# A change to a kernel

A Trainium2 kernel in raw Bass. Each change is traced through the code before it is run; then its result is given, and at the end why.

## The inputs

From the reference program:

~~~python
kernel_name = 'mk_adj_preln_d1_adj_r2_df2ebb'
_drawn_inputs = setup_inputs
def setup_inputs(seed: int=0):
    np.random.seed(seed)
    _w = jnp.asarray
    def _rec_inputs():
        import jax
        import jax.numpy as jnp
        _gk = jax.random.key(seed)
        x = -0.0001538 + 1 * jax.random.normal(jax.random.fold_in(_gk, 1), (32, 256, 384), jnp.float32)
        _a = jax.random.bernoulli(jax.random.fold_in(_gk, 2), 0.0625, (32, 256, 256))
        _a = jnp.logical_or(_a, jnp.eye(256, dtype=bool))
        adj = _a
        return (x, adj)
    x, adj = _rec_inputs()
    def _L0_gnn_setup():
        import jax, jax.numpy as jnp
        import numpy as np
        B, S, H = (4, 1024, 384)
        NUM_HEADS = 6
        HEAD_SIZE = H // NUM_HEADS
        NEG = -9000000000000000.0
        def _heads(x):
            b, s, _ = x.shape
            return x.reshape(b, s, NUM_HEADS, HEAD_SIZE).transpose(0, 2, 1, 3)
        key = jax.random.key(seed)
        ks = jax.random.split(key, 10)
        seq_inputs = jax.random.normal(ks[0], (B, S, H), dtype=jnp.float32)
        gm = jax.random.randint(ks[1], (B, S, S), 0, 2) > 0
        graph_mask = gm | jnp.eye(S, dtype=bool)[None]
        sc = 1.0 / np.sqrt(H)
        Wq = jax.random.normal(ks[2], (H, H), dtype=jnp.float32) * sc
        bq = jnp.zeros((H,), dtype=jnp.float32)
        Wk = jax.random.normal(ks[3], (H, H), dtype=jnp.float32) * sc
        bk = jnp.zeros((H,), dtype=jnp.float32)
        Wv = jax.random.normal(ks[4], (H, H), dtype=jnp.float32) * sc
        bv = jnp.zeros((H,), dtype=jnp.float32)
        Wf = jax.random.normal(ks[5], (H, H), dtype=jnp.float32) * sc
        bf = jnp.zeros((H,), dtype=jnp.float32)
        return {'seq_inputs': seq_inputs, 'Wq': Wq, 'bq': bq, 'Wk': Wk, 'bk': bk, 'Wv': Wv, 'bv': bv, 'Wf': Wf, 'bf': bf, 'graph_mask': graph_mask}
    _L0_gnn_all = _L0_gnn_setup()
    _L0_gnn_in = {k: v for k, v in _L0_gnn_all.items() if k in ('Wq', 'bq', 'Wk', 'bk', 'Wv', 'bv', 'Wf', 'bf')}
    del _L0_gnn_all
    return {'x': x, 'adj': adj, 'L0_gnn_Wq': _L0_gnn_in['Wq'], 'L0_gnn_bq': _L0_gnn_in['bq'], 'L0_gnn_Wk': _L0_gnn_in['Wk'], 'L0_gnn_bk': _L0_gnn_in['bk'], 'L0_gnn_Wv': _L0_gnn_in['Wv'], 'L0_gnn_bv': _L0_gnn_in['bv'], 'L0_gnn_Wf': _L0_gnn_in['Wf'], 'L0_gnn_bf': _L0_gnn_in['bf']}
def setup_inputs(seed=0):
    import zlib
    import numpy as np
    out = dict(_drawn_inputs(seed))
    spreads = {'L0_gnn_bq': (0.0, 0.8),
     'L0_gnn_bk': (0.0, 0.8),
     'L0_gnn_bv': (0.0, 0.1),
     'L0_gnn_bf': (0.0, 0.1)}
    factors = {}
    for name, (base, spread) in spreads.items():
        noise = np.random.default_rng([zlib.crc32(name.encode()), seed]).standard_normal(out[name].shape)
        drawn = base * np.exp(spread * noise) if base else spread * noise
        out[name] = jnp.asarray(drawn.astype(out[name].dtype))
    for name, factor in factors.items():
        out[name] = (out[name] * factor).astype(out[name].dtype)
    return out
~~~

## The kernel

This version passes the check below. Parts that the changes do not touch are left out, as marked.

~~~python
import math
from contextlib import ExitStack
import concourse.bass as bass
from concourse import mybir
F32 = mybir.dt.float32
F16 = mybir.dt.float16
I32 = mybir.dt.int32
# ... lines 8 to 14 stand in the diff
NEG = -9000000000000000.0
H_SCALE = 2.0 ** 10
P_SCALE = 2.0 ** 14
P_RAISE = math.log(P_SCALE)
PE_UNITS = (0, 3)
# ... lines 20 to 27 stand in the diff
    B, S, H = x.shape
    D = H // HEADS
    C = H // P
    QT = S // P
    V1 = D + 1
# ... lines 33 to 35 left out
    assert D * 2 == P and QT == 2 and C == 3 and B % 2 == 0
    ctx = ExitStack()
    with ctx:
        def sb(name, shape, dt):
            return ctx.enter_context(nc.sbuf_tensor(name, shape, dt))
        def bank(name):
            return ctx.enter_context(nc.psum_tensor(name, [P, 512], F32))
        def sem(name):
            return ctx.enter_context(nc.semaphore(name))
        w_raw = sb("w_raw", [P, 4, C, H], F32)
        w_hi = sb("w_hi", [P, 4, C, H], F16)
        w_lo = sb("w_lo", [P, 4, C, H], F16)
        qk_bias = sb("qk_bias", [P, 2, C], F32)
        qk_bias_s = sb("qk_bias_s", [P, 2, C], F32)
        bv_col = sb("bv_col", [P, C], F32)
        bv_wide = sb("bv_wide", [P, C, P], F32)
        bf_row = sb("bf_row", [1, H], F32)
        ones_row = sb("ones_row", [1, P], F32)
        bf_full = sb("bf_full", [P, H], F32)
        zeros = sb("zeros", [P, P], F32)
# ... lines 56 to 68 stand in the diff
        qkv_ratio = sb("qkv_ratio", [P, 3], F32)
        logit_product = sb("logit_product", [P, 2], F32)
        logit_unscale = sb("logit_unscale", [P, 1], F32)
        mask_scale = sb("mask_scale", [P, 1], F32)
        out_unscale = sb("out_unscale", [P, 1], F32)
        x_in = [sb(f"x_in{p}", [P, QT, H], F32) for p in range(RING)]
        adj_in = [sb(f"adj_in{p}", [P, QT, S], adj.dtype) for p in range(2)]
        residual = [sb(f"residual{p}", [P, QT, H], F32) for p in range(RING)]
# ... lines 77 to 82 left out
        normed = sb("normed", [P, QT, H], F32)
# ... lines 84 to 89 left out
        v_lo = [sb(f"v_lo{p}", [P, QT, HEADS, D], F16) for p in range(2)]
# ... lines 91 to 97 left out
        context = [sb(f"context{t}", [P, HEADS, D], F32) for t in range(QT)]
        ct_hi = [sb(f"ct_hi{t}", [P, C, P], F16) for t in range(QT)]
        ct_lo = [sb(f"ct_lo{t}", [P, C, P], F16) for t in range(QT)]
        result = [sb(f"result{t}", [P, H], F32) for t in range(QT)]
        score_bank = [bank("scores0"), bank("scores1")]
        pt_bank = bank("probs_t")
        ctx_bank = bank("ctx")
        ring = [bank(f"ring{n}") for n in range(4)]
        R_HT = ring[0:2]
        R_QK = [ring[0], ring[3], ring[2]]
        R_V = [ring[3], ring[2]]
        R_CT = [ring[1], ring[0]]
        R_OUT = [ring[1], ring[3]]
        ctx_ps = ctx_bank[:, 0:HEADS * V1].rearrange("p (h d) -> p h d", h=HEADS)
        w_in = [sem(f"w_in{n}") for n in range(4)]
        small_in = sem("small_in")
        x_loaded = [sem(f"x_loaded{p}") for p in range(RING)]
        adj_loaded = [sem(f"adj_loaded{p}") for p in range(2)]
        heads_placed = [sem(f"heads_placed{j}") for j in range(C)]
        p_placed = [sem(f"p_placed{u}") for u in range(UNITS)]
        out_stored = [sem(f"out_stored{t}") for t in range(QT)]
        zeros_placed = sem("zeros_placed")
# ... lines 120 to 129 stand in the diff
        bf_ready = sem("bf_ready")
        ones_ready = sem("ones_ready")
        passed = sem("passed")
        moments = sem("moments")
# ... lines 134 to 136 left out
        mask_ready = sem("mask_ready")
# ... lines 138 to 147 left out
        v_lo_ready = sem("v_lo_ready")
# ... lines 149 to 165 left out
        class Batch:
            def __init__(self, i, k):
                self.i, self.k, self.parity, self.slot = i, k, k % 2, k % RING
            def __add__(self, n):
                return Batch(self.i, self.k + n)
            def exists(self):
                return not isinstance(self.i, int) or 0 <= self.k < B
            def index(self):
                return self.i * RING + self.k
            def count(self, per, extra=0):
                assert isinstance(self.i, int) or self.k * per + extra > 0
                return self.i * (RING * per) + (self.k * per + extra)
            def dma_count(self, buffers):
                return self.i * (16 * RING // buffers) + (self.k // buffers + 1) * 16
        def wait(eng, s, value):
            if not isinstance(value, int) or value > 0:
                eng.wait_ge(s, value)
        FIRST_IN_LOOP = 3
        TURNS = (B - 8) // RING
        assert B % RING == 0 and TURNS > 0
# ... lines 186 to 196 stand in the diff
                    cycle(Batch(i, FIRST_IN_LOOP + n))
            for k in range(FIRST_IN_LOOP + RING * TURNS, B + 2):
                cycle(Batch(0, k))
        def nth_dma(u):
# ... lines 201 to 213 left out
        def _(sp):
            def load_x(b):
                sp.dma_start(x_in[b.slot][:], x_v[b.index()]).then_inc(x_loaded[b.slot], 16)
            def load_adj(b):
                sp.dma_start(adj_in[b.parity][:], adj_v[b.index()]).then_inc(adj_loaded[b.parity], 16)
            def store(b, t):
                wait(sp, result_ready, b.count(2, t + 1))
                alone(sp)
                sp.dma_start(out_v[b.index(), t], result[t][:]).then_inc(out_stored[t], 16)
            def place_heads(b, j):
                wait(sp, qk_hi_ready, b.count(C, j + 1))
                wait(sp, qk_lo_ready, b.count(C, j + 1))
                alone(sp)
                for a in range(2):
                    own = slice(D * a, D * a + D)
                    other = slice(D - D * a, 2 * D - D * a)
                    dst, src = heads[b.parity][:, 2 * j + a], split[j]
                    sp.dma_start(dst[own], src[own, 1:4]).then_inc(heads_placed[j], 16)
                    sp.dma_start(dst[other, 0:2], src[own, 0:3:2]).then_inc(heads_placed[j], 16)
            def transpose_probs(b, u):
                if u in PE_UNITS:
                    return
                wait(sp, p_lo_ready, b.count(len(DMA_UNITS), nth_dma(u)))
                alone(sp)
                sp.dma_start_transpose(p_cols[u][:].rearrange("p w a s q -> p (w a s) q"),
# ... lines 239 to 260 stand in the diff
                    place_heads(b, 2)
                if before:
                    transpose_probs(b + -1, 4)
                if (b + -2).exists():
# ... lines 265 to 267 left out
                if here:
                    transpose_probs(b, 0)
                if (b + -2).exists():
                    store(b + -2, 1)
                if here and (b + 4).exists():
                    wait(sp, residual_ready, b.count(2, 2))
                    alone(sp)
                    load_x(b + 4)
                if here:
                    transpose_probs(b, 1)
                if front:
                    place_heads(b + 1, 0)
                if here:
                    transpose_probs(b, 2)
                if front:
                    place_heads(b + 1, 1)
                if (b + 3).exists() and front:
                    wait(sp, mask_ready, (b + 1).count(2, 2))
# ... lines 286 to 290 left out
            for t in range(QT):
                sp.wait_ge(out_stored[t], 16 * (B + 1))
        @block.gpsimd
        def _(pool):
            def normalise(b):
                wait(pool, var_ready, b.count(2, 2))
                pool.tensor_tensor(rstd[:], var_s[:], half[:], ALU.pow).then_inc(rstd_ready, 1)
                pool.wait_ge(rstd_ready, b.count(1, 1))
                wait(pool, ht_ready, b.count(2, 0))
                alone(pool)
                for t in range(QT):
                    pool.tensor_scalar(normed[:, t], x_in[b.slot][:, t], neg_mean[:, t:t + 1],
                                       rstd[:, t:t + 1], ALU.add, ALU.mult).then_inc(norm_ready, 1)
            def make_mask(b):
                wait(pool, adj_loaded[b.parity], b.dma_count(2))
                wait(pool, logits_ready, (b + -1).count(2 * UNITS, 0))
                alone(pool)
                for t in range(QT):
                    pool.tensor_scalar(mask[b.parity][:, t], adj_in[b.parity][:, t], -1.0,
                                       mask_scale[:, 0:1], ALU.add, ALU.mult).then_inc(mask_ready, 1)
            def split_lo(b, j):
                wait(pool, qk_hi_ready, b.count(C, j + 1))
                pool.tensor_tensor(split[j][:, 0:4:3, :], qk32[j][:], split[j][:, 1:3, :],
                                   ALU.subtract).then_inc(qk_lo_ready, 1)
            def add_bias(b):
                wait(pool, x_loaded[b.slot], b.dma_count(RING))
                if (b + -RING).exists():
                    wait(pool, result_ready, (b + -RING).count(2, 2))
                for t in range(QT):
                    pool.tensor_tensor(residual[b.slot][:, t], x_in[b.slot][:, t], bf_full[:],
                                       ALU.add).then_inc(residual_ready, 1)
# ... lines 322 to 327 left out
            pool.memset(ident[:], 0.0).then_inc(pool_const, 1)
            pool.memset(half[:], -0.5).then_inc(pool_const, 1)
            pool.memset(ones_row[:], 1.0).then_inc(pool_const, 1)
            pool.memset(p_raise[:], P_RAISE).then_inc(pool_const, 1)
            pool.wait_ge(pool_const, 4)
# ... lines 333 to 344 stand in the diff
                    normalise(b + 2)
                if here:
                    probs_lo(b, 0)
                if front:
                    make_mask(b + 1)
                if here:
                    probs_lo(b, 1)
                if front:
                    split_lo(b + 1, 0)
                if here:
# ... lines 355 to 364 stand in the diff
                    add_bias(b + 1)
                if here:
                    probs_lo(b, 4)
                if front:
                    split_lo(b + 1, 2)
            cycles(pool, cycle)
        @block.scalar
        def _(act):
            def exps(b, u):
                if u < 3:
                    if (b + -1).exists():
# ... lines 376 to 383 left out
                for a in range(2):
                    act.activation(probs[u % 3][:, a], logits[u % 3][:, a], ACT.Exp,
                                   bias=raised[u % 3][:, a:a + 1], scale=-1.0).then_inc(probs_ready, 1)
            def probs_hi(b, u):
                if u in PE_UNITS:
                    wait(act, pt_ready, b.count(len(PE_UNITS), nth_pe(u)))
                    act.activation(p_cols[u][:, 0].rearrange("p a s q -> p (a s q)"), pt_bank[:],
                                   ACT.Copy).then_inc(pt_hi_ready, 1)
                    return
                wait(act, probs_ready, b.count(2 * UNITS, 2 * u + 2))
                act.activation(p_rows[u][:, 0], probs[u % 3][:], ACT.Copy).then_inc(p_hi_ready, 1)
            def h_hi_part(b):
                for n, (c0, c1, src) in enumerate(((0, 2, R_HT[0]), (2, 3, R_HT[1]))):
                    wait(act, ht_ready, b.count(2, n + 1))
                    act.activation(h_hi[b.parity][:, c0:c1].rearrange("p c s -> p (c s)"),
                                   src[:, 0:(c1 - c0) * S], ACT.Relu).then_inc(h_hi_ready, 1)
            def qk_full(b, j):
                wait(act, qk_ready, b.count(C, j + 1))
                for n in range(2):
                    act.activation(qk32[j][:, n], R_QK[j][:, n * S:(n + 1) * S], ACT.Identity,
                                   bias=qk_bias_s[:, n, j:j + 1], scale=qkv_ratio[:, n:n + 1])\
                       .then_inc(qk32_ready, 1)
            def v_hi_part(b, t):
                wait(act, v_ready, b.count(2, t + 1))
                act.activation(v_hi[b.parity][:, t, :, 0:D], R_V[t][:, 0:H].rearrange("p (h d) -> p h d", d=D),
                               ACT.Copy, scale=qkv_ratio[:, 2:3]).then_inc(v_hi_ready, 1)
            def context_hi(b, t):
                wait(act, ct_ready, b.count(2, t + 1))
                act.activation(ct_hi[t][:].rearrange("p c q -> p (c q)"), R_CT[t][:, 0:H],
                               ACT.Copy).then_inc(ct_hi_ready, 1)
# ... lines 414 to 442 stand in the diff
                    probs_hi(b, 0)
                if front:
                    qk_full(b + 1, 0)
                if here:
# ... lines 447 to 449 left out
                if here:
                    exps(b, 2)
                if front:
                    qk_full(b + 1, 1)
# ... lines 454 to 467 stand in the diff
                    context_hi(b + -1, 1)
                if here:
                    exps(b, 5)
                if front:
                    v_hi_part(b + 1, 0)
            cycles(act, cycle)
        @block.vector
        def _(dve):
            chain = [0]
            def step(*instructions):
                for i in instructions:
                    i.then_inc(dve_chain, 1)
                chain[0] += len(instructions)
                dve.wait_ge(dve_chain, chain[0])
            def mask_and_max(b, u):
                t, j = u // C, u % C
                wait(dve, scores_ready, b.count(UNITS, u + 1))
                if u == 0:
                    wait(dve, mask_ready, b.count(2, 2))
                wait(dve, probs_ready, b.count(2 * UNITS, 2 * u - 4))
                alone(dve)
                for a in range(2):
                    dve.tensor_tensor_reduce(
                        out=logits[u % 3][:, a], in0=score_bank[u % 2][:, a * S:(a + 1) * S],
                        in1=mask[b.parity][:, t], scale=logit_unscale[:, 0:1], scalar=FAR,
                        op0=ALU.add, op1=ALU.min, accum_out=least[u % 3][:, a:a + 1]).then_inc(logits_ready, 1)
# ... lines 494 to 507 left out
            def qk_hi_part(b, j):
                wait(dve, qk32_ready, b.count(2 * C, 2 * j + 2))
                dve.tensor_copy(split[j][:, 1:3], qk32[j][:]).then_inc(qk_hi_ready, 1)
            def v_lo_part(b, t):
                wait(dve, v_hi_ready, b.count(2, t + 1))
                dve.scalar_tensor_tensor(
                    out=v_lo[b.parity][:, t], in0=R_V[t][:, 0:H].rearrange("p (h d) -> p h d", d=D),
                    scalar=qkv_ratio[:, 2:3], in1=v_hi[b.parity][:, t, :, 0:D],
                    op0=ALU.mult, op1=ALU.subtract).then_inc(v_lo_ready, 1)
            def divide(b, t):
                wait(dve, ctx_ready, b.count(UNITS, C * (t + 1)))
                dve.reciprocal(inv_sum[t][:], ctx_ps[:, :, D]).then_inc(inv_ready, 1)
                dve.wait_ge(inv_ready, b.count(2, t + 1))
                dve.tensor_tensor(context[t][:], ctx_ps[:, :, 0:D],
                                  inv_sum[t][:].unsqueeze(2).to_broadcast([P, HEADS, D]),
                                  ALU.mult).then_inc(context_ready, 1)
# ... lines 524 to 528 left out
            def finish(b, t):
# ... lines 530 to 532 left out
                dve.scalar_tensor_tensor(out=result[t][:], in0=R_OUT[t][:, 0:H], scalar=out_unscale[:, 0:1],
                                         in1=residual[b.slot][:, t], op0=ALU.mult,
                                         op1=ALU.add).then_inc(result_ready, 1)
            def layer_stats(b, parts):
                if 0 in parts:
                    wait(dve, x_loaded[b.slot], b.dma_count(RING))
                for t in parts:
                    dve.bn_stats(out=stats[:, t], in_=x_in[b.slot][:, t]).then_inc(moments, 1)
                if 1 not in parts:
                    return
                for t in range(QT):
                    dve.wait_ge(moments, b.count(4, t + 1))
                    alone(dve)
                    dve.bn_aggr(out=mean_var[:, t], in_=stats[:, t]).then_inc(moments, 1)
                dve.wait_ge(moments, b.count(4, 4))
                wait(dve, norm_ready, b.count(2, 0))
                dve.tensor_scalar(var_s[:], mean_var[:, :, 1], EPS, H_SCALE ** -2, ALU.add,
                                  ALU.mult).then_inc(var_ready, 1)
                dve.tensor_scalar(neg_mean[:], mean_var[:, :, 0], -1.0, None,
                                  ALU.mult).then_inc(var_ready, 1)
            def weight_peak(n, out):
# ... lines 554 to 565 stand in the diff
                    out=w_lo[:, n, :, cols], in0=w_raw[:, n, :, cols], scalar=w_scale(n),
                    in1=w_hi[:, n, :, cols], op0=ALU.mult, op1=ALU.subtract).then_inc(w_lo_ready, 1)
# ... lines 568 to 638 stand in the diff
                    qk_hi_part(b + 1, 0)
                if here:
# ... lines 641 to 648 stand in the diff
                    divide(b + -1, 1)
                if front:
# ... lines 651 to 663 stand in the diff
                    layer_stats(b + 3, (1,))
# ... lines 665 to 671 stand in the diff
                    finish(b + -1, 0)
                    context_lo(b + -1, 1)
                if front:
                    v_lo_part(b + 1, 0)
            cycles(dve, cycle)
        @block.tensor
        def _(pe):
            def three(out_ap, a_hi, a_lo, m_hi, m_lo, first, last):
                pe.matmul(out_ap, a_hi, m_hi, start=first, stop=False)
                pe.matmul(out_ap, a_hi, m_lo, start=False, stop=False)
                return pe.matmul(out_ap, a_lo, m_hi, start=False, stop=last)
            def transpose_h(b):
                for t in range(QT):
                    wait(pe, norm_ready, b.count(2, t + 1))
                for n, (c0, c1, dst) in enumerate(((0, 2, R_HT[0]), (2, 3, R_HT[1]))):
                    if (b + -3).exists():
# ... lines 688 to 691 left out
                    for c in range(c0, c1):
                        for t in range(QT):
                            o = (c - c0) * S + t * P
                            mm = pe.transpose(dst[:, o:o + P], normed[:, t, c * P:(c + 1) * P], ident[:])
                    mm.then_inc(ht_ready, 1)
            def project_qk(b, j, parts=(0, 1)):
                if j == 0:
# ... lines 699 to 709 stand in the diff
                                   h_hi[b.parity][:, c], h_lo[b.parity][:, c], c == 0, c == C - 1)
                if 1 in parts:
# ... lines 712 to 718 stand in the diff
                for c in chunks:
                    tok = slice(t * P, (t + 1) * P)
                    mm = three(R_V[t][:, 0:H], h_hi[b.parity][:, c, tok], h_lo[b.parity][:, c, tok],
                               w_hi[:, 2, c], w_lo[:, 2, c], c == 0, c == C - 1)
                if C - 1 in chunks:
                    mm.then_inc(v_ready, 1)
            def scores(b, u):
# ... lines 726 to 729 left out
                for a in range(2):
# ... lines 731 to 734 left out
                    mm = pe.matmul(o, q, h[:, 2], start=False, stop=True)
                mm.then_inc(scores_ready, 1)
            def transpose_probs(b, u):
                wait(pe, pt_lo_ready, b.count(len(PE_UNITS), nth_pe(u) - 1))
                for a in range(2):
                    wait(pe, probs_ready, b.count(2 * UNITS, 2 * u + a + 1))
                    for s in range(QT):
                        o = (a * QT + s) * P
                        mm = pe.transpose(pt_bank[:, o:o + P], probs[u % 3][:, a, s * P:(s + 1) * P], ident[:])
                mm.then_inc(pt_ready, 1)
            def apply_probs(b, u):
# ... lines 746 to 750 left out
                if u == 0:
                    wait(pe, v_lo_ready, b.count(2, 2))
                if j == 0:
                    wait(pe, context_ready, b.count(2, t))
                for a in range(2):
                    h = 2 * j + a
                    for s in range(QT):
# ... lines 758 to 760 left out
                        pe.matmul(ctx_ps[:, h, 0:D], hi, vl, start=False, stop=False)
                        mm = pe.matmul(ctx_ps[:, h], lo, vh, start=False, stop=(s == QT - 1))
                mm.then_inc(ctx_ready, 1)
            def transpose_context(b, t):
                wait(pe, context_ready, b.count(2, t + 1))
                if t == 0 and (b + -1).exists():
                    wait(pe, result_ready, (b + -1).count(2, 1))
                if t == 1 and (b + 2).exists():
                    wait(pe, qk32_ready, (b + 2).count(2 * C, 2))
                for c in range(C):
                    mm = pe.transpose(R_CT[t][:, c * P:(c + 1) * P],
                                      context[t][:, 2 * c:2 * c + 2].rearrange("p h d -> p (h d)"), ident[:])
                mm.then_inc(ct_ready, 1)
            def project_out(b, t):
                wait(pe, ct_lo_ready, b.count(2, t + 1))
                if t == 1 and (b + 2).exists():
                    wait(pe, v_lo_ready, (b + 2).count(2, 1))
                for c in range(C):
                    mm = three(R_OUT[t][:, 0:H], ct_hi[t][:, c], ct_lo[t][:, c],
                               w_hi[:, 3, c], w_lo[:, 3, c], c == 0, c == C - 1)
                mm.then_inc(out_ready, 1)
# ... lines 782 to 789 stand in the diff
            pe.wait_ge(w_in[3], 16)
# ... lines 791 to 799 stand in the diff
                    if u < LAG:
                        if before:
                            apply_probs(b + -1, UNITS - LAG + u)
                    elif here:
                        apply_probs(b, u - LAG)
# ... lines 805 to 812 stand in the diff
                if front:
                    project_qk(b + 1, 0)
                attend(2)
                if before:
# ... lines 817 to 822 stand in the diff
                if b.k == 0:
                    pe.wait_ge(bf_ready, 1)
                attend(4)
                if b.k == 1:
                    pe.wait_ge(w_lo_ready, 10)
                if before:
                    project_out(b + -1, 0)
                if front:
                    project_v(b + 1, 0, (0,))
                attend(5)
                if before:
                    transpose_context(b + -1, 1)
                if front:
                    project_v(b + 1, 0, (1, 2))
                    project_v(b + 1, 1)
# ... lines 838 to 856 left out
~~~

## The check

Each version is built for the chip and then run in the instruction-level simulator with its race detector on. The run must end, and the outputs must be finite and agree with the reference within bounds. A version can fail by a data race, a semaphore race, a deadlock, NaN or inf, wrong values, a read of memory that it has not written, or a refusal by the build. The simulator fills memory that was never written with NaN and refuses most reads of bytes that still belong to an earlier tile. The race detector takes semaphore waits and drains, with what follows from them, as order. Queue order serves between TensorE's matmuls and transposes, except in the row-tile case below; on another engine it does not order a compute instruction's write after an earlier compute instruction's read, whatever the distance. It also counts as data races, when nothing orders them, two engines on one PSUM bank and 32-partition quadrant, reads included; two matmuls from different row tiles of one tiling mode into one bank and quadrant; and two Pool instructions in which different Q7 cores both read or both write the same 16 partitions, the cores being counted from each operand's start partition. A wait on an engine's compute instruction covers its earlier compute instructions. Most reads of SBUF or PSUM bytes last written under another tensor's name are refused, padding included.

## Change 1, to the kernel above

~~~diff
--- before.py
+++ after.py
@@ -8,7 +8,6 @@
 ALU = mybir.AluOpType
 ACT = mybir.ActivationFunctionType
 AX_X = mybir.AxisListType.X
-ALL_MAX = bass.bass_isa.ReduceOp.max
 P = 128
 HEADS = 6
 EPS = 1e-5
@@ -20,8 +19,10 @@
 TOP = 2.0 ** 14
 LEAST = 2.0 ** -60
 LEAST_QK = 2.0 ** -10
+W_COL = (0, 1, 4)
 EXPONENT = 0x7F800000
 WARM_UPS = 22
+WARM_UPS_MORE = 14
 FAR = 3.0e38
 RING = 4
 def gnn_attention(nc, x, adj, Wq, bq, Wk, bk, Wv, bv, Wf, bf, out):
@@ -56,13 +57,11 @@
         ident = sb("ident", [P, P], F32)
         half = sb("half", [P, QT], F32)
         p_raise = sb("p_raise", [P, 1], F32)
-        qkv_peak = sb("qkv_peak", [P, 6], F32)
-        qkv_peak_all = sb("qkv_peak_all", [P, 6], F32)
+        peak = sb("peak", [P, 6], F32)
+        peak_all = sb("peak_all", [P, 6], F32)
         qkv_bound = sb("qkv_bound", [P, 6], F32)
         qkv_scale = sb("qkv_scale", [P, 6], F32)
         qkv_unscale = sb("qkv_unscale", [P, 6], F32)
-        f_peak = sb("f_peak", [P, 1], F32)
-        f_peak_all = sb("f_peak_all", [P, 1], F32)
         f_bound = sb("f_bound", [P, 1], F32)
         f_scale = sb("f_scale", [P, 1], F32)
         f_unscale = sb("f_unscale", [P, 1], F32)
@@ -120,10 +119,13 @@
         dve_chain = sem("dve_chain")
         pool_const = sem("pool_const")
         peak_ready = sem("peak_ready")
+        peaks_spread = sem("peaks_spread")
         peaks_joined = sem("peaks_joined")
+        pool_chain = sem("pool_chain")
         scales_ready = sem("scales_ready")
         factors_ready = sem("factors_ready")
         wide_ready = sem("wide_ready")
+        table_loaded = sem("table_loaded")
         w_hi_ready = sem("w_hi_ready")
         w_lo_ready = sem("w_lo_ready")
         bias_ps_ready = sem("bias_ps_ready")
@@ -186,11 +188,11 @@
         def pair(j):
             return slice(j * P, (j + 1) * P)
         def w_scale(n):
-            return f_scale[:, 0:1] if n == 3 else qkv_scale[:, n:n + 1]
+            return f_scale[:, 0:1] if n == 3 else qkv_scale[:, W_COL[n]:W_COL[n] + 1]
         def alone(eng):
             eng.sem_inc(passed, 1)
         def cycles(eng, cycle):
-            for k in range(-1, FIRST_IN_LOOP):
+            for k in range(FIRST_IN_LOOP):
                 cycle(Batch(0, k))
             with eng.Fori(0, TURNS) as i:
                 for n in range(RING):
@@ -239,22 +241,19 @@
                                        p_rows[u][:].rearrange("p w a k -> p (w a k)")).then_inc(p_placed[u], 16)
             def load_w(n, W):
                 sp.dma_start(w_raw[:, n], W.rearrange("(c p) n -> p c n", p=P)).then_inc(w_in[n], 16)
-            def load_column(dst, src):
-                sp.dma_start(dst, src.rearrange("(c p) -> p c", p=P),
-                             allow_slow_non_contiguous=True).then_inc(small_in, 16)
             load_x(Batch(0, 0))
             load_w(0, Wq)
             load_w(1, Wk)
-            load_column(qk_bias[:, 0], bq)
-            load_column(qk_bias[:, 1], bk)
-            load_column(bv_col[:], bv)
-            sp.dma_start(bf_row[:], bf.rearrange("(a n) -> a n", a=1)).then_inc(small_in, 16)
             load_w(2, Wv)
             load_w(3, Wf)
             load_adj(Batch(0, 0))
             for k in range(1, RING):
                 load_x(Batch(0, k))
             load_adj(Batch(0, 1))
+            place_heads(Batch(0, 0), 0)
+            place_heads(Batch(0, 0), 1)
+            sp.wait_ge(mask_ready, 2)
+            load_adj(Batch(0, 2))
             def cycle(b):
                 here, before, front = b.exists(), (b + -1).exists(), (b + 1).exists()
                 if here:
@@ -333,12 +332,36 @@
             pool.affine_select(out=ident[:], in_=ident[:], compare_op=ALU.not_equal, fill=1.0, base=0,
                                pattern=[[-1, P]], channel_multiplier=1).then_inc(pool_const, 1)
             normalise(Batch(0, 0))
-            pool.wait_ge(peak_ready, 6)
-            pool.partition_all_reduce(qkv_peak_all[:], qkv_peak[:], P, ALL_MAX).then_inc(peaks_joined, 1)
-            pool.wait_ge(factors_ready, 2)
+            def chained(count):
+                pool.wait_ge(pool_chain, count)
+            pool.wait_ge(small_in, 64)
+            pool.wait_ge(scales_ready, 1)
+            pool.tensor_tensor(qkv_ratio[:, 0:2], qkv_scale[:, 2:4], qkv_unscale[:, 0:2],
+                               ALU.mult).then_inc(pool_chain, 1)
+            pool.tensor_tensor(logit_product[:, 0:1], qkv_unscale[:, 2:3], qkv_unscale[:, 3:4],
+                               ALU.mult).then_inc(pool_chain, 1)
+            pool.tensor_tensor(logit_product[:, 1:2], qkv_scale[:, 2:3], qkv_scale[:, 3:4],
+                               ALU.mult).then_inc(pool_chain, 1)
+            for n in range(2):
+                pool.tensor_scalar(qk_bias_s[:, n], qk_bias[:, n], qkv_scale[:, 2 + n:3 + n], None,
+                                   ALU.mult).then_inc(factors_ready, 1)
+            chained(3)
+            pool.tensor_scalar(qkv_ratio[:, 0:2], qkv_ratio[:, 0:2], 1.0 / H_SCALE, None,
+                               ALU.mult).then_inc(factors_ready, 1)
+            pool.tensor_scalar(logit_unscale[:], logit_product[:, 0:1], -1.0 / D ** 0.5, None,
+                               ALU.mult).then_inc(factors_ready, 1)
+            pool.tensor_scalar(mask_scale[:], logit_product[:, 1:2], -NEG * D ** 0.5, None,
+                               ALU.mult).then_inc(factors_ready, 1)
+            pool.wait_ge(factors_ready, 5)
+            make_mask(Batch(0, 0))
+            split_lo(Batch(0, 0), 0)
+            normalise(Batch(0, 1))
+            split_lo(Batch(0, 0), 1)
+            split_lo(Batch(0, 0), 2)
+            pool.wait_ge(bf_ready, 1)
+            add_bias(Batch(0, 0))
             def cycle(b):
                 here, before, front = b.exists(), (b + -1).exists(), (b + 1).exists()
-                first = b.k == -1
                 if before:
                     probs_lo(b + -1, 5)
                 if (b + 2).exists():
@@ -355,10 +378,6 @@
                     probs_lo(b, 2)
                 if front:
                     split_lo(b + 1, 1)
-                    if first:
-                        pool.wait_ge(peak_ready, 7)
-                        pool.partition_all_reduce(f_peak_all[:], f_peak[:], P, ALL_MAX).then_inc(peaks_joined, 1)
-                        pool.wait_ge(bf_ready, 1)
                 if here:
                     probs_lo(b, 3)
                 if front:
@@ -414,29 +433,44 @@
             def weights_hi(n, cols=slice(0, H)):
                 act.activation(w_hi[:, n, :, cols], w_raw[:, n, :, cols], ACT.Copy,
                                scale=w_scale(n)).then_inc(w_hi_ready, 1)
+            def load_column(dst, src):
+                act.dma_start(dst, src.rearrange("(c p) -> p c", p=P),
+                              allow_slow_non_contiguous=True).then_inc(small_in, 16)
+            load_column(qk_bias[:, 0], bq)
+            load_column(qk_bias[:, 1], bk)
+            load_column(bv_col[:], bv)
+            act.dma_start(bf_row[:], bf.rearrange("(a n) -> a n", a=1)).then_inc(small_in, 16)
             act.wait_ge(dve_chain, 1)
+            act.wait_ge(pool_const, 5)
+            act.activation(bv_wide[:, 0], zeros[:], ACT.Exp).then_inc(table_loaded, 1)
+            act.wait_ge(table_loaded, 1)
+            h_hi_part(Batch(0, 0))
+            act.wait_ge(scales_ready, 1)
+            for j in range(C):
+                for n in range(2):
+                    weights_hi(n, pair(j))
+            act.wait_ge(factors_ready, 5)
+            qk_full(Batch(0, 0), 0)
             act.wait_ge(small_in, 64)
-            act.wait_ge(pool_const, 5)
             for c in range(C):
                 act.activation(bv_wide[:, c], zeros[:], ACT.Identity,
                                bias=bv_col[:, c:c + 1]).then_inc(wide_ready, 1)
-            h_hi_part(Batch(0, 0))
-            act.wait_ge(scales_ready, 1)
-            for j in range(C):
-                if j == C - 1:
-                    weights_hi(2)
-                for n in range(2):
-                    weights_hi(n, pair(j))
-            act.wait_ge(factors_ready, 2)
+            qk_full(Batch(0, 0), 1)
+            qk_full(Batch(0, 0), 2)
+            act.wait_ge(bias_ps_ready, 1)
+            act.activation(bf_full[:], ctx_bank[:, 0:H], ACT.Copy).then_inc(bf_ready, 1)
+            act.wait_ge(scales_ready, 2)
+            weights_hi(2)
             def cycle(b):
                 here, before, front = b.exists(), (b + -1).exists(), (b + 1).exists()
-                first = b.k == -1
                 if before:
                     probs_hi(b + -1, 5)
-                if front and not first:
+                if front:
                     h_hi_part(b + 1)
                 if here:
                     exps(b, 0)
+                if b.k == 0:
+                    v_hi_part(b, 0)
                 if here:
                     v_hi_part(b, 1)
                     exps(b, 1)
@@ -454,14 +488,14 @@
                 if here:
                     probs_hi(b, 2)
                     exps(b, 3)
-                if b.k == 0:
-                    act.wait_ge(scales_ready, 2)
-                    weights_hi(3)
                 if front:
                     qk_full(b + 1, 2)
                 if here:
                     exps(b, 4)
                     probs_hi(b, 3)
+                if b.k == 0:
+                    act.wait_ge(scales_ready, 3)
+                    weights_hi(3)
                 if here:
                     probs_hi(b, 4)
                 if before:
@@ -554,12 +588,18 @@
                 dve.wait_ge(w_in[n], 16)
                 dve.tensor_reduce(out, w_raw[:, n].rearrange("p c n -> p (c n)"), AX_X, ALU.max,
                                   apply_absolute_value=True).then_inc(peak_ready, 1)
-            def powers(bounds, scales, unscales, nth):
-                step(dve.tensor_scalar(bounds[:].bitcast(I32), bounds[:].bitcast(I32), EXPONENT, None,
+            def powers(cols, bounds, scales, unscales, nth):
+                step(dve.tensor_scalar(bounds[:, cols].bitcast(I32), bounds[:, cols].bitcast(I32), EXPONENT, None,
                                        ALU.bitwise_and))
-                step(dve.tensor_scalar(unscales[:], bounds[:], 1.0 / TOP, None, ALU.mult))
-                dve.reciprocal(scales[:], unscales[:]).then_inc(scales_ready, 1)
+                step(dve.tensor_scalar(unscales[:, cols], bounds[:, cols], 1.0 / TOP, None, ALU.mult))
+                dve.reciprocal(scales[:, cols], unscales[:, cols]).then_inc(scales_ready, 1)
                 dve.wait_ge(scales_ready, nth)
+            def join_peaks(spread, cols, nth):
+                dve.wait_ge(peaks_spread, nth)
+                n = cols.stop - cols.start
+                dve.tensor_reduce(peak_all[:, cols], spread[:, 0:n * P].rearrange("p (n q) -> p n q", n=n), AX_X,
+                                  ALU.max).then_inc(peaks_joined, 1)
+                dve.wait_ge(peaks_joined, nth)
             def weights_lo(n, nth, cols=slice(0, H)):
                 dve.wait_ge(w_hi_ready, nth)
                 dve.scalar_tensor_tensor(
@@ -568,71 +608,64 @@
             for t in range(QT):
                 dve.sem_inc(out_stored[t], 16)
             step(dve.memset(zeros[:], 0.0))
-            dve.memset(qkv_peak[:, 5:6], 0.0).then_inc(peak_ready, 1)
             for p in range(2):
                 dve.memset(v_hi[p][:, :, :, D:V1], 1.0).then_inc(ones_ready, 1)
                 for a in range(2):
                     other = slice(D - D * a, 2 * D - D * a)
                     dve.memset(heads[p][other, a:HEADS:2, 2], 0.0).then_inc(zeros_placed, 1)
             layer_stats(Batch(0, 0), (0, 1))
-            weight_peak(0, qkv_peak[:, 0:1])
-            weight_peak(1, qkv_peak[:, 1:2])
+            weight_peak(0, peak[:, 0:1])
+            weight_peak(1, peak[:, 1:2])
             dve.wait_ge(small_in, 64)
             for n in range(2):
-                dve.tensor_reduce(qkv_peak[:, 3 + n:4 + n], qk_bias[:, n], AX_X, ALU.max,
+                dve.tensor_reduce(peak[:, 2 + n:3 + n], qk_bias[:, n], AX_X, ALU.max,
                                   apply_absolute_value=True).then_inc(peak_ready, 1)
-            weight_peak(2, qkv_peak[:, 2:3])
+            join_peaks(pt_bank, slice(0, 4), 1)
+            step(dve.tensor_scalar(qkv_bound[:, 0:2], peak_all[:, 0:2], LEAST, None, ALU.max),
+                 dve.scalar_tensor_tensor(out=qkv_bound[:, 2:4], in0=peak_all[:, 0:2], scalar=float(H),
+                                          in1=peak_all[:, 2:4], op0=ALU.mult, op1=ALU.add))
+            step(dve.tensor_scalar(qkv_bound[:, 2:4], qkv_bound[:, 2:4], LEAST_QK, None, ALU.max))
+            powers(slice(0, 4), qkv_bound, qkv_scale, qkv_unscale, 1)
             h_lo_part(Batch(0, 0))
-            dve.wait_ge(peaks_joined, 1)
-            step(dve.tensor_scalar(qkv_bound[:, 0:3], qkv_peak_all[:, 0:3], LEAST, None, ALU.max),
-                 dve.scalar_tensor_tensor(out=qkv_bound[:, 3:6], in0=qkv_peak_all[:, 0:3], scalar=float(H),
-                                          in1=qkv_peak_all[:, 3:6], op0=ALU.mult, op1=ALU.add))
-            step(dve.tensor_scalar(qkv_bound[:, 3:5], qkv_bound[:, 3:5], LEAST_QK, None, ALU.max),
-                 dve.tensor_scalar(qkv_bound[:, 5:6], qkv_bound[:, 5:6], LEAST, None, ALU.max))
-            powers(qkv_bound, qkv_scale, qkv_unscale, 1)
-            weights_lo(0, 1, pair(0))
-            weights_lo(1, 2, pair(0))
-            step(dve.scalar_tensor_tensor(out=qkv_ratio[:], in0=qkv_scale[:, 3:6], scalar=1.0 / H_SCALE,
-                                          in1=qkv_unscale[:, 0:3], op0=ALU.mult, op1=ALU.mult),
-                 dve.tensor_tensor(logit_product[:, 0:1], qkv_unscale[:, 3:4], qkv_unscale[:, 4:5], ALU.mult),
-                 dve.tensor_tensor(logit_product[:, 1:2], qkv_scale[:, 3:4], qkv_scale[:, 4:5], ALU.mult),
-                 dve.tensor_scalar(qk_bias_s[:, 0], qk_bias[:, 0], qkv_scale[:, 3:4], None, ALU.mult),
-                 dve.tensor_scalar(qk_bias_s[:, 1], qk_bias[:, 1], qkv_scale[:, 4:5], None, ALU.mult))
-            dve.tensor_scalar(logit_unscale[:], logit_product[:, 0:1], -1.0 / D ** 0.5, None,
-                              ALU.mult).then_inc(factors_ready, 1)
-            dve.tensor_scalar(mask_scale[:], logit_product[:, 1:2], -NEG * D ** 0.5, None,
-                              ALU.mult).then_inc(factors_ready, 1)
-            dve.wait_ge(factors_ready, 2)
+            for j in range(C):
+                for n in range(2):
+                    weights_lo(n, 2 * j + n + 1, pair(j))
+            qk_hi_part(Batch(0, 0), 0)
+            layer_stats(Batch(0, 1), (0, 1))
+            qk_hi_part(Batch(0, 0), 1)
+            weight_peak(2, peak[:, 4:5])
+            qk_hi_part(Batch(0, 0), 2)
+            join_peaks(pt_bank, slice(4, 5), 2)
+            step(dve.tensor_scalar(qkv_bound[:, 4:5], peak_all[:, 4:5], LEAST, None, ALU.max),
+                 dve.tensor_scalar(qkv_bound[:, 5:6], peak_all[:, 4:5], float(H), LEAST, ALU.mult, ALU.max))
+            powers(slice(4, 6), qkv_bound, qkv_scale, qkv_unscale, 2)
+            step(dve.scalar_tensor_tensor(out=qkv_ratio[:, 2:3], in0=qkv_scale[:, 5:6], scalar=1.0 / H_SCALE,
+                                          in1=qkv_unscale[:, 4:5], op0=ALU.mult, op1=ALU.mult))
+            weights_lo(2, 7)
             def scale_output():
-                dve.wait_ge(peaks_joined, 2)
-                step(dve.tensor_scalar(f_bound[:], f_peak_all[:], LEAST, None, ALU.max))
-                powers(f_bound, f_scale, f_unscale, 2)
+                join_peaks(ring[1], slice(5, 6), 3)
+                step(dve.tensor_scalar(f_bound[:], peak_all[:, 5:6], LEAST, None, ALU.max))
+                powers(slice(0, 1), f_bound, f_scale, f_unscale, 3)
                 step(dve.tensor_tensor(out_unscale[:], qkv_unscale[:, 5:6], f_unscale[:], ALU.mult))
             def cycle(b):
                 here, before, front = b.exists(), (b + -1).exists(), (b + 1).exists()
-                first = b.k == -1
                 if here:
                     mask_and_max(b, 0)
                 if before:
                     divide(b + -1, 0)
-                if front and not first:
+                if front:
                     h_lo_part(b + 1)
-                if first:
-                    weights_lo(0, 3, pair(1))
-                    weights_lo(1, 4, pair(1))
-                    weights_lo(2, 5)
                 if here:
                     mask_and_max(b, 1)
+                if b.k == 0:
+                    v_lo_part(b, 0)
+                if here:
                     v_lo_part(b, 1)
                 if (b + -2).exists():
                     finish(b + -2, 1)
-                if first:
-                    weights_lo(0, 6, pair(2))
-                    weights_lo(1, 7, pair(2))
-                    dve.wait_ge(bias_ps_ready, 1)
-                    dve.tensor_copy(bf_full[:], ctx_bank[:, 0:H]).then_inc(bf_ready, 1)
                 if b.k == 0:
-                    scale_output()
+                    weight_peak(3, peak[:, 5:6])
+                    layer_stats(b + 2, (0, 1))
                 if here:
                     mask_and_max(b, 2)
                 if front:
@@ -641,8 +674,6 @@
                     probs_lo(b, 0)
                 if before:
                     context_lo(b + -1, 0)
-                if first:
-                    layer_stats(b + 2, (0, 1))
                 if here:
                     mask_and_max(b, 3)
                 if before:
@@ -651,13 +682,10 @@
                     qk_hi_part(b + 1, 1)
                 if (b + 3).exists():
                     layer_stats(b + 3, (0,))
-                if first:
-                    weight_peak(3, f_peak[:])
+                if b.k == 0:
+                    scale_output()
                 if here:
                     mask_and_max(b, 4)
-                if b.k == 0:
-                    weights_lo(3, 8, pair(0))
-                    weights_lo(3, 8, pair(1))
                 if front:
                     qk_hi_part(b + 1, 2)
                 if (b + 3).exists():
@@ -665,7 +693,7 @@
                 if here:
                     mask_and_max(b, 5)
                 if b.k == 0:
-                    weights_lo(3, 8, pair(2))
+                    weights_lo(3, 8)
                 if here:
                     probs_lo(b, 3)
                 if before:
@@ -699,11 +727,13 @@
                     wait(pe, h_lo_ready, b.count(2, 2))
                 if j == 1 and (b + -3).exists():
                     wait(pe, result_ready, (b + -3).count(2, 2))
+                elif j == 1 and (b + -1).exists():
+                    wait(pe, v_lo_ready, (b + -1).count(2, 1))
                 if j == 2 and (b + -1).exists():
                     wait(pe, v_lo_ready, (b + -1).count(2, 2))
                 for n in parts:
                     if not (b + -1).exists():
-                        pe.wait_ge(w_lo_ready, 2 * j + n + (2 if j == C - 1 else 1))
+                        pe.wait_ge(w_lo_ready, 2 * j + n + 1)
                     for c in range(C):
                         col = pair(j)
                         mm = three(R_QK[j][:, n * S:(n + 1) * S], w_hi[:, n, c, col], w_lo[:, n, c, col],
@@ -712,7 +742,7 @@
                     mm.then_inc(qk_ready, 1)
             def project_v(b, t, chunks=range(C)):
                 if not (b + -1).exists():
-                    pe.wait_ge(w_lo_ready, 5)
+                    pe.wait_ge(w_lo_ready, 7)
                     pe.wait_ge(ones_ready, 2)
                 if 0 in chunks:
                     wait(pe, qk32_ready, b.count(2 * C, 4 + 2 * t))
@@ -782,8 +812,19 @@
             pe.wait_ge(dve_chain, 1)
             for _ in range(WARM_UPS):
                 pe.matmul(ring[2][:, 0:P], zeros[:], zeros[:], start=True, stop=True)
+            def spread_peaks(bank, cols):
+                for n in range(cols.start, cols.stop):
+                    o = (n - cols.start) * P
+                    mm = pe.transpose(bank[:, o:o + P], peak[:, n:n + 1].to_broadcast([P, P]), ident[:])
+                mm.then_inc(peaks_spread, 1)
             pe.wait_ge(pool_const, 5)
             transpose_h(Batch(0, 0))
+            pe.wait_ge(peak_ready, 4)
+            spread_peaks(pt_bank, slice(0, 4))
+            for _ in range(WARM_UPS_MORE):
+                pe.matmul(ring[2][:, 0:P], zeros[:], zeros[:], start=True, stop=True)
+            for j in range(C):
+                project_qk(Batch(0, 0), j)
             pe.wait_ge(small_in, 64)
             pe.matmul(ctx_bank[:, 0:H], ones_row[:], bf_row[:], start=True, stop=False)
             pe.wait_ge(wide_ready, C)
@@ -791,9 +832,11 @@
             for c in range(C):
                 mm = pe.matmul(ctx_bank[:, 0:H], bv_wide[:, c], w_raw[:, 3, c], start=False, stop=(c == C - 1))
             mm.then_inc(bias_ps_ready, 1)
+            pe.wait_ge(peak_ready, 5)
+            pe.wait_ge(peaks_joined, 1)
+            spread_peaks(pt_bank, slice(4, 5))
             def cycle(b):
                 here, before, front = b.exists(), (b + -1).exists(), (b + 1).exists()
-                first = b.k == -1
                 def attend(u):
                     if here:
                         scores(b, u)
@@ -805,8 +848,11 @@
                     if here and u - 1 in PE_UNITS:
                         transpose_probs(b, u - 1)
                 attend(0)
-                if front and not first:
+                if front:
                     transpose_h(b + 1)
+                if b.k == 0:
+                    project_v(b, 0)
+                    project_v(b, 1)
                 if (b + -2).exists():
                     project_out(b + -2, 1)
                 attend(1)
@@ -817,6 +863,9 @@
                     transpose_context(b + -1, 0)
                 if front:
                     project_qk(b + 1, 1)
+                if b.k == 0:
+                    pe.wait_ge(peak_ready, 6)
+                    spread_peaks(ring[1], slice(5, 6))
                 attend(3)
                 if front:
                     project_qk(b + 1, 2)
~~~

### Trace

1. Hunks in order.
   - `ALL_MAX` goes. `W_COL = (0, 1, 4)` and `WARM_UPS_MORE = 14` arrive.
   - `qkv_peak` and `f_peak` become `peak` and `peak_all`, each [P, 6]. Semaphores `peaks_spread`, `pool_chain` and `table_loaded` are new.
   - `w_scale` uses `W_COL`. The prologue loop is `range(FIRST_IN_LOOP)`, so cycle -1 is unrolled by hand.
   - SP: small loads move to the scalar queue; heads 0 and 1 of batch 0 and `load_adj` of batch 2 are written out.
   - Pool: all-reduces go; factor products on `pool_chain` and `factors_ready`, plus batch 0 mask, splits, normalise(1) and `add_bias`.
   - Scalar: `load_column`, a table-load Exp into `bv_wide[:, 0]`, weights, `qk_full`, the `bf_full` copy; `weights_hi(3)` waits `scales_ready` 3.
   - Vector: `powers(cols, ...)`, `join_peaks`, new set-up; `weights_lo` calls are regrouped; `scale_output` reads `ring[1]`.
   - Tensor: a new wait for `j == 1`, `w_lo_ready` thresholds `2 * j + n + 1` and 7, `spread_peaks` into `pt_bank` and `ring[1]`, `project_v(0)` in cycle 0.

2. Are the peak columns written before PE reads them? `weight_peak(0)` and `weight_peak(1)` give `peak_ready` 1 and 2, the two bias reduces give 3 and 4, and PE waits 4 before `spread_peaks(pt_bank, slice(0, 4))`. `weight_peak(2)` gives 5 for column 4, and `weight_peak(3)` in cycle 0 gives 6 for column 5. Every column read has its writer behind a wait.

3. Can the spread banks collide? `join_peaks` waits `peaks_spread` 1 before the first `pt_bank` read, and PE waits `peaks_joined` 1 before its second spread. The third goes to `ring[1]`, last holding batch 1's transposed h. `project_qk(1, 0)` stands earlier on PE and waits `h_lo_ready` for batch 1; the vector part also follows the scalar part of h that it subtracts. Its next printed overwrite is `transpose_h(2)` in cycle 1, after `scores(1, 0)`. The waits in `scores` are left out. The join itself precedes `mask_and_max(0, 4)` on the vector queue.

4. Do the pool factor products read finished values? `scales_ready` 1 follows `powers(slice(0, 4), ...)`, whose unscales pass through `step`. `chained(3)` covers three `pool_chain` increments before the in-place `qkv_ratio` scaling. `factors_ready` gets 2 + 3 = 5, and both consumers wait 5. Column 2 of `qkv_ratio` is written by the vector engine through `step`, before `weights_lo(2, 7)`. The scalar engine reads it only after `v_ready`, which follows PE's `pe.wait_ge(w_lo_ready, 7)`. Both halves close.

5. Could `bv_wide[:, 0]` race with the Identity write over it? `act.wait_ge(table_loaded, 1)` separates them. `bf_full` is read by pool only after `bf_ready`, incremented by the scalar copy that waits `bias_ps_ready`.

6. Can the set-up lock up? PE needs `w_lo_ready` 1 to 6 for batch 0. The scalar engine produces `w_hi_ready` 1 to 6 after `scales_ready` 1, and the vector loop waits `2 * j + n + 1` = 1, 2, 3, 4, 5, 6. Then `qk_full` needs `qk_ready` and `factors_ready` 5, both available. PE's bias matmuls wait `wide_ready` 3, issued after `qk_full(0, 0)`. Its second spread waits `peak_ready` 5, produced after `qk_hi_part(0, 1)`. `scales_ready` 2 then frees `weights_hi(2)`, making `w_hi_ready` 7. No cycle appears.

7. Does the new `j == 1` wait hold? For b = 1, `(b + -1).count(2, 1)` = 1, given by `v_lo_part(0, 0)` in cycle 0 before the vector engine's later work. For b = 2 it is 3, from `v_lo_part(1, 0)` at the end of cycle 0. For b = 3 the older `result_ready` branch is taken. All are reachable.

8. Are the `w_lo_ready` waits consistent with the regrouped calls? In the old code the increments are 2 for `pair(0)`, 2 for `pair(1)`, 1 for n = 2, 2 for `pair(2)`, which is 7, then three `weights_lo(3, 8, pair(...))`, giving 10. In the new code the loop `for j in range(C): for n in range(2)` gives 6, `weights_lo(2, 7)` gives 7, and in cycle 0 the single `weights_lo(3, 8)` gives 8. Each call increments by one, whatever its columns, through `.then_inc(w_lo_ready, 1)`.

9. Who waits for more than 8? The tensor cycle holds `if b.k == 1:` followed by `pe.wait_ge(w_lo_ready, 10)`, ahead of `project_out(b + -1, 0)`. The hunks around it end at `spread_peaks(ring[1], slice(5, 6))` before `attend(3)` and `project_qk(b + 1, 2)`; none alters this line. The prologue runs k = 0, 1, 2, so `b.k == 1` is met once. Could a later call supply 9 and 10? The remaining `weights_lo` call sites are all counted, none has `b.k == 1`, and no other printed line increments that semaphore. The old total of exactly 10 also matches the printed calls.

10. What happens at that wait? In cycle 1, after `attend(4)`, PE stands at 8 against 10 for ever. `project_out(0, 0)` never issues, so `out_ready` for batch 0 never comes, `finish(0, 0)` does not run, and SP never stores the result. Later scores also stop, so the vector, scalar and pool queues run dry. The Trainium skill names this class, an unsatisfiable semaphore wait, as a usual kernel-level cause of a hang.

11. Might something be met before it? The remaining early accesses: `layer_stats(0 + 2)` in cycle 0 needs `norm_ready` 4, given by `normalise` of batches 0 and 1 in the set-up. `load_adj(Batch(0, 2))` follows `mask_ready` 2, so `adj_in[0]` is free. The broadcast `peak[:, n:n + 1].to_broadcast([P, P])` is an fp32 SBUF operand with dim 0 stepping partitions and a zero free step, transposed to 128 fp32 columns; four fill exactly one 2 KiB bank.

12. Weighing: no race or unwritten read emerges in the set-up, while the wait for 10 against a total of 8 fails on every schedule. The forecast is a hang of the tensor queue in cycle 1, with all other engines eventually stalled behind it.

Verdict before the run: it deadlocks (chance of passing: 3 in 100).

### Result

The version deadlocked.

~~~text
DeadlockException: Deadlock detected!
simulate(): machine quiescent with 8 timeline(s) still parked — deadlock:
  The program has branches, so an instruction said to be still to come may never run.
  Core 0: PE is stuck at I-4098 (EventSemaphore, just before kernel.py:708): w_lo_ready (Sem134) is 8 and must be >= 10. Everything found on this core that adds to it has run; DVE I-2547 (TensorScalarPtr, kernel.py:605) is the last in program order.
  Core 0: ACT is stuck at I-1417 (Activation, kernel.py:431): ct_ready (Sem167) is 1 and must be >= 2. PE I-4134 (Matmult, kernel.py:801) would add 1, but comes 32 instructions after I-4098, where PE is stuck; 22 more instructions would add to it.
  Core 0: SP is stuck at I-161 (EventSemaphore, just before kernel.py:224): result_ready (Sem171) is 0 and must be >= 1. DVE I-2625 (TensorScalarPtr, kernel.py:567) would add 1, but comes 7 instructions after I-2617, where DVE is stuck; 23 more instructions would add to it.
  Core 0: PL is stuck at I-857 (TensorTensor, kernel.py:325): p_hi_ready (Sem159) is 7 and must be >= 8. ACT I-1428 (Activation, kernel.py:413) would add 1, but comes 6 instructions after I-1417, where ACT is stuck; 40 more instructions would add to it.
  Core 0: DVE is stuck at I-2617 (EventSemaphore, just before kernel.py:524): scores_ready (Sem155) is 11 and must be >= 12. PE I-4116 (Matmult, kernel.py:765) would add 1, but comes 16 instructions after I-4098, where PE is stuck; 60 more instructions would add to it.
~~~

## Trying a fix

Step 9 already found this fault: PE is stuck at I-4098 on `pe.wait_ge(w_lo_ready, 10)`, where w_lo_ready is 8 and every increment has run. The repair can supply the new total, since the single `weights_lo(3, 8)` covers all columns.

~~~diff
--- before.py
+++ after.py
@@ -874,5 +874,5 @@
                 attend(4)
                 if b.k == 1:
-                    pe.wait_ge(w_lo_ready, 10)
+                    pe.wait_ge(w_lo_ready, 8)
                 if before:
                     project_out(b + -1, 0)
~~~

The calls give 6 + 1 + 1 = 8, so the wait is met and still covers the whole of `w_lo[:, 3]`, whose writer itself waits for `w_hi_ready` 8. The grouping of the weight halves stays as the change made it. What remains is a fault hidden behind the stall, in `project_out`, `finish` or the loop cycles. The output factors come from `peak` column 5 through `scale_output`, and their columns agree, so a pass is likely. Chance of passing: 89 in 100.

The patched version passed the check.

The pass confirms that a wait for 8 is met and that no fault hidden behind the stall shows in the later cycles; the patched version was not run on a chip. The patch cures the fault: 8 is the full total, so `project_out(0, 0)` still waits for the call that writes all of `w_lo[:, 3]`. It gives up no overlap and no part of the change, and the other printed waits on `w_lo_ready` already fit the new count.

## Why change 1 failed

A wait for at least a count can be met only if the increments in the program reach that count. This comes from the code's arithmetic. Before the change the calls gave 2 + 2 + 1 + 2 + 3 = 10, so the same line was met. A chip would hang too: the Trainium skill, "Debugging Trainium Hangs", lists unsatisfiable semaphore waits as a cause (not run).

The trace in hindsight. The forecast was right. Steps 8 and 9 decided it, and step 10 placed the stop correctly, in cycle 1 after `attend(4)`. The run reaching cycle 1 settles step 6's question about a set-up lock-up. Step 3 left the waits in `scores` open because those lines are left out. The patched version, which differs only in the wait value, passed, so the simulator met no fault in the spread banks, the factor products or the broadcast transpose; for a chip that remains not run.

To carry over. When a change alters the increments that a semaphore gets, as by merging or splitting the calls that give them, recount them and compare the counts with every wait on that semaphore, including waits on lines that the diff leaves untouched.
